# First raw-Bass version of the whole pre-LN block: layernorm, RoPE causal GQA attention, output projection and NVFP4 GELU MLP, with software-pipelined loops and hand-written semaphores

A Trainium2 kernel in raw Bass, reviewed for correctness before it was run.

## The reference

~~~python
import numpy as np
import jax
import jax.numpy as jnp
def _softmax(x, axis=-1):
    return jax.nn.softmax(x, axis=axis)
def _gelu(x):
    return jax.nn.gelu(x, approximate=True)
def _silu(x):
    return jax.nn.silu(x)
def _sigmoid(x):
    return jax.nn.sigmoid(x)
def _layernorm(x, axis=-1, eps=1e-05):
    m = jnp.mean(x, axis=axis, keepdims=True)
    v = jnp.var(x, axis=axis, keepdims=True)
    return (x - m) / jnp.sqrt(v + eps)
def _scatter_add(tgt, idx, src, axis=0):
    return tgt.at[idx].add(src)
def _segment_sum(src, seg, n):
    return jax.ops.segment_sum(src, seg, n)
kernel_name = 'mk_seq_preln_d1_jaxref_r4_9e2440'
def setup_inputs(seed: int=0):
    np.random.seed(seed)
    _w = jnp.asarray
    def _L0_attn_setup():
        import jax, jax.numpy as jnp
        import numpy as np
        B, T, D = (2, 512, 512)
        QH, KVH = (16, 4)
        HD = D // QH
        def rotate_half(x):
            d = x.shape[-1] // 2
            return jnp.concatenate([-x[..., d:], x[..., :d]], axis=-1)
        def rope_tables(head_dim, seq_len, theta=10000.0):
            freqs = 1.0 / theta ** (jnp.arange(0, head_dim, 2, dtype=jnp.float32) / head_dim)
            t = jnp.arange(seq_len, dtype=jnp.float32)
            ang = t[:, None] * freqs[None, :]
            cos = jnp.tile(jnp.cos(ang), (1, 2))
            sin = jnp.tile(jnp.sin(ang), (1, 2))
            return (cos, sin)
        def apply_rope(x, cos, sin):
            c = cos[None, None, :, :]
            s = sin[None, None, :, :]
            return x * c + rotate_half(x) * s
        key = jax.random.key(seed)
        kx, kq, kk, kv, ko = jax.random.split(key, 5)
        scale = D ** (-0.5)
        return {'x': jax.random.normal(kx, (B, T, D), dtype=jnp.float32), 'wq': jax.random.normal(kq, (D, D), dtype=jnp.float32) * scale, 'wk': jax.random.normal(kk, (D, KVH * HD), dtype=jnp.float32) * scale, 'wv': jax.random.normal(kv, (D, KVH * HD), dtype=jnp.float32) * scale, 'wo': jax.random.normal(ko, (D, D), dtype=jnp.float32) * scale}
    _L0_attn_in = _L0_attn_setup()
    def _L0_ffn_setup():
        import jax, jax.numpy as jnp
        import numpy as np
        BLOCK_SIZE = 32
        HIDDEN_SIZE = 512
        MLP_DIM = 4096
        NVFP4_LUT = jnp.array([0.0, 0.5, 1.0, 1.5, 2.0, 3.0, 4.0, 6.0, 0.0, -0.5, -1.0, -1.5, -2.0, -3.0, -4.0, -6.0], dtype=jnp.float32)
        def dequant_nvfp4(W_packed, scales, block=BLOCK_SIZE):
            N = W_packed.shape[0]
            low = W_packed & 15
            high = W_packed >> 4 & 15
            idx = jnp.stack([low, high], axis=-1).reshape(N, -1)
            vals = NVFP4_LUT[idx]
            K = vals.shape[1]
            vals = vals.reshape(N, K // block, block) * scales[:, :, None]
            return vals.reshape(N, K)
        key = jax.random.key(seed)
        ks = jax.random.split(key, 7)
        x = jax.random.normal(ks[0], (4, 32, HIDDEN_SIZE), dtype=jnp.float32)
        gate_W_packed = jax.random.randint(ks[1], (MLP_DIM, HIDDEN_SIZE // 2), 0, 64, dtype=jnp.int32)
        gate_scales = jax.random.uniform(ks[2], (MLP_DIM, HIDDEN_SIZE // BLOCK_SIZE), dtype=jnp.float32) * 0.1 + 0.001
        up_W_packed = jax.random.randint(ks[3], (MLP_DIM, HIDDEN_SIZE // 2), 0, 64, dtype=jnp.int32)
        up_scales = jax.random.uniform(ks[4], (MLP_DIM, HIDDEN_SIZE // BLOCK_SIZE), dtype=jnp.float32) * 0.1 + 0.001
        down_W_packed = jax.random.randint(ks[5], (HIDDEN_SIZE, MLP_DIM // 2), 0, 64, dtype=jnp.int32)
        down_scales = jax.random.uniform(ks[6], (HIDDEN_SIZE, MLP_DIM // BLOCK_SIZE), dtype=jnp.float32) * 0.1 + 0.001
        return {'x': x, 'gate_W_packed': gate_W_packed, 'gate_scales': gate_scales, 'up_W_packed': up_W_packed, 'up_scales': up_scales, 'down_W_packed': down_W_packed, 'down_scales': down_scales}
    _L0_ffn_in = _L0_ffn_setup()
    _d = {'L0_attn_x': _L0_attn_in['x'], 'L0_attn_wq': _L0_attn_in['wq'], 'L0_attn_wk': _L0_attn_in['wk'], 'L0_attn_wv': _L0_attn_in['wv'], 'L0_attn_wo': _L0_attn_in['wo'], 'L0_ffn_gate_W_packed': _L0_ffn_in['gate_W_packed'], 'L0_ffn_gate_scales': _L0_ffn_in['gate_scales'], 'L0_ffn_up_W_packed': _L0_ffn_in['up_W_packed'], 'L0_ffn_up_scales': _L0_ffn_in['up_scales'], 'L0_ffn_down_W_packed': _L0_ffn_in['down_W_packed'], 'L0_ffn_down_scales': _L0_ffn_in['down_scales']}
    _x0 = _d['L0_attn_x']
    _d['L0_attn_x'] = jax.random.normal(jax.random.fold_in(jax.random.key(seed), 1), (2, 1024, 512), dtype=_x0.dtype)
    del _x0
    return _d
def reference(L0_attn_x, L0_attn_wq, L0_attn_wk, L0_attn_wv, L0_attn_wo, L0_ffn_gate_W_packed, L0_ffn_gate_scales, L0_ffn_up_W_packed, L0_ffn_up_scales, L0_ffn_down_W_packed, L0_ffn_down_scales):
    def _L0_attn_ref(x, wq, wk, wv, wo):
        import jax, jax.numpy as jnp
        import numpy as np
        B, T, D = (2, 512, 512)
        QH, KVH = (16, 4)
        HD = D // QH
        def rotate_half(x):
            d = x.shape[-1] // 2
            return jnp.concatenate([-x[..., d:], x[..., :d]], axis=-1)
        def rope_tables(head_dim, seq_len, theta=10000.0):
            freqs = 1.0 / theta ** (jnp.arange(0, head_dim, 2, dtype=jnp.float32) / head_dim)
            t = jnp.arange(seq_len, dtype=jnp.float32)
            ang = t[:, None] * freqs[None, :]
            cos = jnp.tile(jnp.cos(ang), (1, 2))
            sin = jnp.tile(jnp.sin(ang), (1, 2))
            return (cos, sin)
        def apply_rope(x, cos, sin):
            c = cos[None, None, :, :]
            s = sin[None, None, :, :]
            return x * c + rotate_half(x) * s
        b, t, d = x.shape
        cos, sin = rope_tables(HD, t)
        q = (x @ wq).reshape(b, t, QH, HD).transpose(0, 2, 1, 3)
        k = (x @ wk).reshape(b, t, KVH, HD).transpose(0, 2, 1, 3)
        v = (x @ wv).reshape(b, t, KVH, HD).transpose(0, 2, 1, 3)
        q = apply_rope(q, cos, sin)
        k = apply_rope(k, cos, sin)
        g = QH // KVH
        k = jnp.repeat(k, g, axis=1)
        v = jnp.repeat(v, g, axis=1)
        attn = jnp.einsum('bhqd,bhkd->bhqk', q, k) / np.sqrt(HD)
        mask = jnp.triu(jnp.ones((t, t), dtype=bool), k=1)
        attn = jnp.where(mask[None, None], -jnp.inf, attn)
        attn = jax.nn.softmax(attn, axis=-1)
        out = jnp.einsum('bhqk,bhkd->bhqd', attn, v)
        out = out.transpose(0, 2, 1, 3).reshape(b, t, d)
        return out @ wo
    def _L0_ffn_ref(x, gate_W_packed, gate_scales, up_W_packed, up_scales, down_W_packed, down_scales):
        import jax, jax.numpy as jnp
        import numpy as np
        BLOCK_SIZE = 32
        HIDDEN_SIZE = 512
        MLP_DIM = 4096
        NVFP4_LUT = jnp.array([0.0, 0.5, 1.0, 1.5, 2.0, 3.0, 4.0, 6.0, 0.0, -0.5, -1.0, -1.5, -2.0, -3.0, -4.0, -6.0], dtype=jnp.float32)
        def dequant_nvfp4(W_packed, scales, block=BLOCK_SIZE):
            N = W_packed.shape[0]
            low = W_packed & 15
            high = W_packed >> 4 & 15
            idx = jnp.stack([low, high], axis=-1).reshape(N, -1)
            vals = NVFP4_LUT[idx]
            K = vals.shape[1]
            vals = vals.reshape(N, K // block, block) * scales[:, :, None]
            return vals.reshape(N, K)
        B, S, H = x.shape
        xt = x.reshape(B * S, H)
        Wg = dequant_nvfp4(gate_W_packed, gate_scales)
        Wu = dequant_nvfp4(up_W_packed, up_scales)
        Wd = dequant_nvfp4(down_W_packed, down_scales)
        gate = jnp.einsum('th,nh->tn', xt, Wg)
        up = jnp.einsum('th,nh->tn', xt, Wu)
        gelu = jnp.tanh(0.7978845608028654 * (gate + 0.044715 * gate ** 3)) * gate * 0.5 + gate * 0.5
        inter = gelu * up
        out = jnp.einsum('tn,hn->th', inter, Wd)
        return out.reshape(B, S, H)
    x = L0_attn_x
    x = x + _L0_attn_ref(_layernorm(x, axis=-1), L0_attn_wq, L0_attn_wk, L0_attn_wv, L0_attn_wo)
    x = x + _L0_ffn_ref(_layernorm(x, axis=-1), L0_ffn_gate_W_packed, L0_ffn_gate_scales, L0_ffn_up_W_packed, L0_ffn_up_scales, L0_ffn_down_W_packed, L0_ffn_down_scales)
    return x
_drawn_inputs = setup_inputs
def setup_inputs(seed=0):
    import zlib
    import numpy as np
    out = dict(_drawn_inputs(seed))
    spreads = {}
    factors = {}
    for name, (base, spread) in spreads.items():
        noise = np.random.default_rng([zlib.crc32(name.encode()), seed]).standard_normal(out[name].shape)
        drawn = base * np.exp(spread * noise) if base else spread * noise
        out[name] = jnp.asarray(drawn.astype(out[name].dtype))
    for name, factor in factors.items():
        out[name] = (out[name] * factor).astype(out[name].dtype)
    return out
~~~

## The kernel

A first version; none has passed the check yet.

The kernel runs the whole block on one core in four phases: QKV with RoPE, attention, output projection with the second layernorm, and the gated MLP. Each phase is a software pipeline across all engines, written with a `Slots` helper that peels a prologue and epilogue around a hardware loop. In the QKV, output projection and MLP matmuls, precision comes from splitting fp32 operands into fp32r high and low parts and multiplying three ways. FP4 codes are unpacked on chip through an fp8e5 bit pattern, and the first MLP weight group is unpacked ahead of the projection phase so that the MLP can start at once.

~~~python
from contextlib import ExitStack
import concourse.bass as bass
import numpy as np
from concourse import mybir
F32 = mybir.dt.float32
F32R = mybir.dt.float32r
BF16 = mybir.dt.bfloat16
FP8 = mybir.dt.float8e5
I32 = mybir.dt.int32
U32 = mybir.dt.uint32
ALU = mybir.AluOpType
ACT = mybir.ActivationFunctionType
AX_X = mybir.AxisListType.X
P = 128
B, T, D = 2, 1024, 512
HEADS, KV_HEADS, HD = 16, 4, 32
REP = HEADS // KV_HEADS
KV = KV_HEADS * HD
MLP, QBLOCK = 4096, 32
TILES = B * T // P
QT_TILES = T // P
DC = D // P
BANK = 512
EPS = 1e-5
MASKED = -1e30
GELU_C, GELU_A = 0.7978845608028654, 0.044715
GROUP = 2 * P
GROUPS = MLP // GROUP
CHUNKS = B * T // BANK
WORDS = D // 2 * GROUP // P
CODE_SCALE = float(2 ** 14)
class Slots:
    def __init__(self, count, period, first, lag):
        self.count, self.period, self.first, self.lag = count, period, first, lag
    def run(self, eng, emit):
        loops = (self.count - self.first) // self.period
        for j in range(self.first):
            emit(0, j)
        with eng.Fori(0, loops) as k:
            for j in range(self.first, self.first + self.period):
                emit(k, j)
        for j in range(self.first, self.count + self.lag - loops * self.period):
            emit(loops, j)
    def live(self, k, j):
        return not isinstance(k, int) or 0 <= self.period * k + j < self.count
def wait(eng, sem, value):
    if not isinstance(value, int) or value > 0:
        eng.wait_ge(sem, value)
def block_kernel(nc, x_in, wq_in, wk_in, wv_in, wo_in, rope_in, codes_in, scales_in, out):
    with ExitStack() as ctx:
        def sem(name):
            return ctx.enter_context(nc.semaphore(name))
        def in_scope(scope):
            return lambda name, cols, dt=F32: scope.enter_context(nc.sbuf_tensor(name, [P, cols], dt))
        sb = in_scope(ctx)
        x_res = sb("x_res", TILES * D)
        ident = sb("ident", P)
        ident_bf = sb("ident_bf", P, BF16)
        causal = sb("causal", P, BF16)
        stats = sb("stats", 2 * 6)
        mean_var = sb("mean_var", 4 * 2)
        var_eps = sb("var_eps", 4)
        rstd = sb("rstd", 4)
        minus_half = sb("minus_half", 1)
        xn = [sb(f"xn{r}", D) for r in range(2)]
        lhs_hi = [sb(f"lhs_hi{r}", D, F32R) for r in range(2)]
        lhs_lo = [sb(f"lhs_lo{r}", D, F32R) for r in range(2)]
        neg_max = sb("neg_max", 4)
        row_sum = sb("row_sum", 2 * REP)
        inv_sum = sb("inv_sum", REP)
        with ExitStack() as scope_c:
            sb = in_scope(scope_c)
            q_nat = sb("q_nat", KV_HEADS * TILES * P)
            wo_hi = sb("wo_hi", DC * D, F32R)
            wo_lo = sb("wo_lo", DC * D, F32R)
            with ExitStack() as scope_ab:
                sb = in_scope(scope_ab)
                v_nat = sb("v_nat", KV_HEADS * TILES * HD)
                k_stack = sb("k_stack", KV_HEADS * TILES * P, F32R)
                with ExitStack() as scope_a:
                    sb = in_scope(scope_a)
                    W = D + 2 * KV
                    w_raw = sb("w_raw", DC * W)
                    w_hi = sb("w_hi", DC * W, F32R)
                    w_lo = sb("w_lo", DC * W, F32R)
                    rope = sb("rope", TILES * 4 * HD)
                    qk_raw = [sb(f"qk_raw{r}", D + KV) for r in range(2)]
                    by_cos = [sb(f"by_cos{r}", D + KV) for r in range(2)]
                    by_sin = [sb(f"by_sin{r}", D + KV) for r in range(2)]
                    k_nat = [sb(f"k_nat{r}", KV) for r in range(2)]
                    k_parts = [sb(f"k_parts{r}", 4 * KV, F32R) for r in range(2)]
                sb = in_scope(scope_ab)
                wo_raw = sb("wo_raw", DC * D)
                probs = [sb(f"probs{r}", T) for r in range(4)]
                probs_t = [sb(f"probs_t{r}", BANK) for r in range(4)]
                q_parts = [sb(f"q_parts{r}", REP * 4 * HD, F32R) for r in range(2)]
                q_stack = [sb(f"q_stack{r}", REP * P, F32R) for r in range(2)]
                attn = [sb(f"attn{r}", D) for r in range(2)]
            with ExitStack() as scope_d:
                sb = in_scope(scope_d)
                xt_hi = sb("xt_hi", DC * B * T, F32R)
                xt_lo = sb("xt_lo", DC * B * T, F32R)
                wg_hi, wg_lo = [None, None], [None, None]
                wg_hi[0] = sb("wg_hi0", 6 * WORDS, F32R)
                wg_lo[0] = sb("wg_lo0", 6 * WORDS, F32R)
                codes = sb("codes", 3 * WORDS, I32)
                scales = sb("scales", 3 * WORDS)
                bits_a = sb("bits_a", WORDS, U32)
                bits_b = sb("bits_b", WORDS, U32)
                w_full = sb("w_full", 2 * WORDS)
        sb = in_scope(ctx)
        wg_hi[1] = sb("wg_hi1", 6 * WORDS, F32R)
        wg_lo[1] = sb("wg_lo1", 6 * WORDS, F32R)
        act_hi = [sb(f"act_hi{r}", BANK, F32R) for r in range(4)]
        act_lo = [sb(f"act_lo{r}", BANK, F32R) for r in range(4)]
        y_buf = [sb(f"y_buf{r}", BANK) for r in range(2)]
        psum = ctx.enter_context(nc.psum_tensor("psum", [P, 8 * BANK], F32))
        def bank(n, cols=BANK, at=0):
            return psum[:, n * BANK + at:n * BANK + at + cols]
        x_in_dma = [sem("x_in_dma0"), sem("x_in_dma1")]
        w_dma, rope_dma, wo_dma = sem("w_dma"), sem("rope_dma"), sem("wo_dma")
        consts = sem("consts")
        w_hi_done, w_lo_done = sem("w_hi_done"), sem("w_lo_done")
        wo_hi_done, wo_lo_done = sem("wo_hi_done"), sem("wo_lo_done")
        a_stats, a_mean, a_veps, a_rstd, a_xn = (sem("a_" + n) for n in ("stats", "mean", "veps", "rstd", "xn"))
        a_xt_ps, a_xt_hi, a_xt_lo = sem("a_xt_ps"), sem("a_xt_hi"), sem("a_xt_lo")
        a_qkv_ps, a_qkv_sb, a_rope, a_rotated, a_k_hi, a_k_parts, a_kt_ps, a_kt_sb = (sem("a_" + n) for n in (
            "qkv_ps", "qkv_sb", "rope", "rotated", "k_hi", "k_parts", "kt_ps", "kt_sb"))
        b_q_hi, b_q_parts, b_qt_ps, b_qt_sb = sem("b_q_hi"), sem("b_q_parts"), sem("b_qt_ps"), sem("b_qt_sb")
        b_scores, b_max, b_exp, b_pt_ps, b_pt_act, b_pt_dve, b_pv, b_inv, b_out = (sem("b_" + n) for n in (
            "scores", "max", "exp", "pt_ps", "pt_act", "pt_dve", "pv", "inv", "out"))
        c_attn, c_at_ps, c_at_hi, c_at_lo, c_proj, c_x, c_stats, c_mean, c_veps, c_rstd, c_xn, c_xt_ps, c_xt_hi, \
            c_xt_lo = (sem("c_" + n) for n in ("attn", "at_ps", "at_hi", "at_lo", "proj", "x", "stats", "mean",
                                               "veps", "rstd", "xn", "xt_ps", "xt_hi", "xt_lo"))
        codes_dma, scales_dma = sem("codes_dma"), sem("scales_dma")
        d_bits, d_w, d_w_hi, d_w_lo = sem("d_bits"), sem("d_w"), sem("d_w_hi"), sem("d_w_lo")
        d_gate, d_up, d_square, d_inner, d_tanh, d_gelu, d_y, d_y_hi, d_y_lo, d_down, d_acc = (
            sem("d_" + n) for n in ("gate", "up", "square", "inner", "tanh", "gelu", "y", "y_hi", "y_lo", "down",
                                    "acc"))
        out_dma = sem("out_dma")
        def wait_apart(eng, sem, value):
            wait(eng, sem, value)
            if not isinstance(value, int):
                reg = carrier[eng.engine]
                eng.reg_add(reg, reg, 0)
        carrier = {}
        def f32(ap):
            return ap.bitcast(F32)
        def by_g(ap, cols):
            return ap.rearrange("p (g c) -> p g c", g=KV_HEADS, c=cols)
        A = Slots(TILES, period=4, first=6, lag=4)
        def x_tile(t):
            return x_res[:, bass.ds(t * D, D)]
        PAIR_STEPS = QT_TILES * REP
        BS = Slots(KV_HEADS * B * PAIR_STEPS, period=PAIR_STEPS, first=8, lag=4)
        def step(k, j):
            s = j % PAIR_STEPS
            return k + j // PAIR_STEPS, s // REP, s % REP, PAIR_STEPS * k + j
        def n_parts(i):
            return -(-(i + 1) // 4)
        PAIR_PARTS = REP * sum(n_parts(i) for i in range(QT_TILES))
        def part(k, j, c=0):
            s = j % PAIR_STEPS
            before = sum(n_parts(r // REP) for r in range(s)) + c
            return PAIR_PARTS * (k + j // PAIR_STEPS) + before, before
        def evacuated(eng, k, j, c, ago):
            n, r = part(k, j, c)
            half = PAIR_PARTS // 2 * (k + j // PAIR_STEPS) + (r - ago) // 2 + 1
            wait(eng, b_pt_dve if (r - ago) % 2 else b_pt_act, half)
        C = Slots(TILES, period=2, first=6, lag=4)
        GROUP_ITEMS = CHUNKS * 2
        DS = Slots(GROUPS * GROUP_ITEMS, period=2 * GROUP_ITEMS, first=4, lag=2)
        PIECE_AT = {2: 0, 4: 1, 6: 2}
        def piece(k, j):
            if j % GROUP_ITEMS in PIECE_AT and DS.live(k, j + GROUP_ITEMS):
                m = PIECE_AT[j % GROUP_ITEMS]
                g = j // GROUP_ITEMS + 1
                return m, g % 2, 6 * k + 3 * g + m
            return None
        def columns(buf, m):
            return buf[:, m * 2 * WORDS:(m + 1) * 2 * WORDS]
        block = ctx.enter_context(nc.Block())
        @block.sync
        def _(sp):
            for u in range(TILES // 2):
                wait(sp, x_in_dma[u % 2], 16 * (u // 2))
                sp.dma_start(x_res[:, u * 2 * D:(u + 1) * 2 * D].rearrange("p (n d) -> p n d", n=2),
                             x_in[u * 2 * P:(u + 1) * 2 * P, :].rearrange("(n p) d -> p n d", p=P)
                             ).then_inc(x_in_dma[u % 2], 16)
            sp.wait_ge(a_kt_sb, TILES)
            sp.wait_ge(a_k_parts, TILES)
            sp.dma_start(wo_raw[:].rearrange("p (c n) -> p c n", c=DC),
                         wo_in.rearrange("(c p) n -> p c n", p=P)).then_inc(wo_dma, 16)
            sp.wait_ge(b_out, KV_HEADS * TILES)
            sp.wait_ge(wo_lo_done, 1)
            with sp.Fori(0, GROUPS) as g:
                sp.wait_ge(d_w, g * 3)
                sp.dma_start(codes[:], codes_in[bass.ds(g, 1), :, :].rearrange("g p w -> (g p) w")
                             ).then_inc(codes_dma, 16)
                sp.dma_start(scales[:], scales_in[bass.ds(g, 1), :, :].rearrange("g s w -> (g s) w").unsqueeze(1)
                             .broadcast_to([P // 16, 16, 3 * WORDS])).then_inc(scales_dma, 16)
            for j in range(CHUNKS):
                sp.wait_ge(d_acc, 4 * ((GROUPS - 1) * CHUNKS + j + 1))
                sp.dma_start(out[j * BANK:(j + 1) * BANK, :].rearrange("(n p) d -> p n d", p=P),
                             x_res[:, j * 4 * D:(j + 1) * 4 * D].rearrange("p (n d) -> p n d", n=4)
                             ).then_inc(out_dma, 16)
            sp.wait_ge(out_dma, 16 * CHUNKS)
        @block.gpsimd
        def _(pool):
            carrier[pool.engine] = pool.alloc_register("carrier")
            pool.reg_mov(carrier[pool.engine], 0)
            pool.memset(minus_half[:], -0.5).then_inc(consts, 1)
            pool.memset(ident[:], 0.0).then_inc(consts, 1)
            pool.memset(ident_bf[:], 0.0).then_inc(consts, 1)
            pool.memset(causal[:], 0.0).then_inc(consts, 1)
            pool.wait_ge(consts, 4)
            for m in (ident, ident_bf):
                pool.affine_select(out=m[:], in_=m[:], compare_op=ALU.not_equal, fill=1.0, base=0,
                                   pattern=[[-1, P]], channel_multiplier=1).then_inc(consts, 1)
            pool.affine_select(out=causal[:], in_=causal[:], compare_op=ALU.is_ge, fill=MASKED, base=0,
                               pattern=[[-1, P]], channel_multiplier=1).then_inc(consts, 1)
            def inverse_deviation(t, r, mean_sem, veps_sem, rstd_sem):
                wait_apart(pool, mean_sem, t + 1)
                pool.tensor_scalar(var_eps[:, r:r + 1], mean_var[:, 2 * r + 1:2 * r + 2], EPS, None,
                                   ALU.add).then_inc(veps_sem, 1)
                pool.wait_ge(veps_sem, t + 1)
                pool.tensor_tensor(rstd[:, r:r + 1], var_eps[:, r:r + 1], minus_half[:],
                                   ALU.pow).then_inc(rstd_sem, 1)
            def slot_a(k, j):
                t, r = A.period * k + j, j % 4
                if A.live(k, j):
                    inverse_deviation(t, r, a_mean, a_veps, a_rstd)
                if A.live(k, j - 3):
                    t, r = t - 3, (j - 3) % 2
                    wait_apart(pool, a_rope, t + 1)
                    wait_apart(pool, a_k_hi, t - 1)
                    cos, sin = (s[r][:].rearrange("p (h a d) -> p h a d", a=2, d=HD // 2) for s in (by_cos, by_sin))
                    q_out = q_nat[:].rearrange("p (g c) -> p g c", g=KV_HEADS)[:, :, bass.ds(t * P, P)]
                    k_out = k_nat[r][:].rearrange("p (h a d) -> p h a d", a=2, d=HD // 2)
                    for a in range(2):
                        pool.tensor_tensor(
                            q_out.rearrange("p g (h a d) -> p g h a d", a=2, d=HD // 2)[:, :, :, a, :],
                            cos[:, 0:HEADS, a, :].rearrange("p (g h) d -> p g h d", g=KV_HEADS),
                            sin[:, 0:HEADS, 1 - a, :].rearrange("p (g h) d -> p g h d", g=KV_HEADS), ALU.add)
                        rot = pool.tensor_tensor(k_out[:, :, a, :], cos[:, HEADS:, a, :], sin[:, HEADS:, 1 - a, :],
                                                 ALU.add)
                    rot.then_inc(a_rotated, 1)
                    wait_apart(pool, a_rotated, t + 1)
                    wait_apart(pool, a_kt_ps, t - 1)
                    parts = k_parts[r][:].rearrange("p (g s d) -> p g s d", g=KV_HEADS, s=4)
                    twice = k_nat[r][:].rearrange("p (g d) -> p g d", d=HD).unsqueeze(2).broadcast_to(
                        [P, KV_HEADS, 2, HD])
                    pool.tensor_copy(parts[:, :, 0:2, :], twice).then_inc(a_k_hi, 1)
                    pool.wait_ge(a_k_hi, t + 1)
                    pool.tensor_tensor(parts[:, :, 2:4, :], twice, f32(parts[:, :, 0:2, :]),
                                       ALU.subtract).then_inc(a_k_parts, 1)
            A.run(pool, slot_a)
            pool.wait_ge(a_kt_sb, TILES)
            units = Slots(KV_HEADS * TILES, period=2, first=2, lag=0)
            def unit(k, j):
                u, r = 2 * k + j, j % 2
                wait_apart(pool, b_qt_ps, u - 1)
                parts = q_parts[r][:].rearrange("p (h a s d) -> p h a s d", h=REP, a=2, s=2)
                twice = q_nat[:, bass.ds(u * P, P)].rearrange("p (h d) -> p h d", h=REP).unsqueeze(2).broadcast_to(
                    [P, REP, 2, HD])
                pool.tensor_copy(parts[:, :, :, 0, :], twice).then_inc(b_q_hi, 1)
                wait_apart(pool, b_q_hi, u + 1)
                pool.tensor_tensor(parts[:, :, :, 1, :], twice, f32(parts[:, :, :, 0, :]),
                                   ALU.subtract).then_inc(b_q_parts, 1)
            units.run(pool, unit)
            pool.wait_ge(b_out, KV_HEADS * TILES)
            def slot_c(k, j):
                t = 2 * k + j
                if C.live(k, j):
                    wait_apart(pool, c_at_ps, t - 1)
                    pool.tensor_copy(by_g(attn[j % 2][:], P),
                                     q_nat[:].rearrange("p (g c) -> p g c", g=KV_HEADS)[:, :, bass.ds(t * P, P)]
                                     ).then_inc(c_attn, 1)
                if C.live(k, j - 2):
                    inverse_deviation(t - 2, j % 2, c_mean, c_veps, c_rstd)
            C.run(pool, slot_c)
            def weights_low(m, buf, n):
                pool.wait_ge(d_w_hi, n + 1)
                pool.tensor_tensor(columns(wg_lo[buf], m), w_full[:], f32(columns(wg_hi[buf], m)),
                                   ALU.subtract).then_inc(d_w_lo, 1)
            for m in range(3):
                weights_low(m, 0, m)
            def slot_d(k, j):
                s = DS.period * k + j
                if p := piece(k, j):
                    weights_low(*p)
                if DS.live(k, j):
                    pool.wait_ge(d_y_hi, s + 1)
                    pool.tensor_tensor(act_lo[j % 4][:], y_buf[j % 2][:], f32(act_hi[j % 4][:]),
                                       ALU.subtract).then_inc(d_y_lo, 1)
            DS.run(pool, slot_d)
        @block.scalar
        def _(act):
            w3 = w_raw[:].rearrange("p (c n) -> p c n", c=DC)
            for src, at, n in ((wq_in, 0, D), (wk_in, D, KV), (wv_in, D + KV, KV)):
                act.dma_start(w3[:, :, at:at + n], src.rearrange("(c p) n -> p c n", p=P)).then_inc(w_dma, 16)
            for b in range(B):
                act.dma_start(rope[:].rearrange("p (b n c) -> p b n c", b=B, n=QT_TILES)[:, b],
                              rope_in.rearrange("(n p) c -> p n c", p=P)).then_inc(rope_dma, 16)
            act.wait_ge(w_dma, 48)
            act.activation(w_hi[:], w_raw[:], ACT.Copy).then_inc(w_hi_done, 1)
            def slot_a(k, j):
                t = A.period * k + j
                if A.live(k, j - 1):
                    r = (j - 1) % 2
                    act.wait_ge(a_xt_ps, t)
                    wait(act, a_qkv_ps, t - 2)
                    act.activation(lhs_hi[r][:], bank(r), ACT.Copy).then_inc(a_xt_hi, 1)
                if A.live(k, j - 4):
                    act.wait_ge(a_kt_ps, t - 3)
                    act.activation(by_g(k_stack[:], B * T)[:, :, bass.ds((t - 4) * P, P)],
                                   by_g(bank(6 + j % 2), P), ACT.Copy).then_inc(a_kt_sb, 1)
                if A.live(k, j - 2):
                    r = j % 2
                    act.wait_ge(a_qkv_ps, t - 1)
                    wait(act, a_rope, t - 3)
                    act.activation(by_g(v_nat[:], TILES * HD)[:, :, bass.ds((t - 2) * HD, HD)],
                                   by_g(bank(3 + 2 * r, KV, KV), HD), ACT.Copy)
                    act.activation(qk_raw[r][:], psum[:, (2 + 2 * r) * BANK:(2 + 2 * r) * BANK + D + KV],
                                   ACT.Copy).then_inc(a_qkv_sb, 1)
            A.run(act, slot_a)
            act.wait_ge(wo_dma, 16)
            act.activation(wo_hi[:], wo_raw[:], ACT.Copy).then_inc(wo_hi_done, 1)
            def queries_out(r, u):
                act.wait_ge(b_qt_ps, u + 1)
                wait(act, b_scores, REP * (u - 1))
                act.activation(q_stack[r][:], bank(7), ACT.Copy).then_inc(b_qt_sb, 1)
            queries_out(0, 0)
            def slot_b(k, j):
                if BS.live(k, j):
                    _, i, h, s = step(k, j)
                    keys = (i + 1) * P
                    u = QT_TILES * k + j // REP
                    act.wait_ge(b_max, s + 1)
                    if not isinstance(k, int) or s >= 4:
                        wait(act, b_pt_ps, part(k, j - 3)[0])
                    if h == 0:
                        wait(act, b_out, u - 1)
                    act.activation(probs[j % 4][:, 0:keys], psum[:, j % 2 * 2 * BANK:j % 2 * 2 * BANK + keys], ACT.Exp,
                                   bias=neg_max[:, j % 4:j % 4 + 1],
                                   accum_out=row_sum[:, (i % 2) * REP + h:(i % 2) * REP + h + 1]).then_inc(b_exp, 1)
                if BS.live(k, j - 2):
                    _, i, h, s = step(k, j - 2)
                    for c in range(n_parts(i)):
                        n, r = part(k, j - 2, c)
                        if r % 2 == 0:
                            cols = min(i + 1 - 4 * c, 4) * P
                            act.wait_ge(b_pt_ps, n + 1)
                            wait(act, b_pv, n - 3)
                            act.activation(probs_t[r % 4][:, 0:cols], bank(4, cols), ACT.Copy).then_inc(b_pt_act, 1)
                if j % REP == 1 and BS.live(k, j + 3):
                    queries_out((j + 3) // REP % 2, QT_TILES * k + (j + 3) // REP)
            BS.run(act, slot_b)
            def weights_high(m, buf, n):
                act.wait_ge(d_w, n + 1)
                act.activation(columns(wg_hi[buf], m), w_full[:], ACT.Copy).then_inc(d_w_hi, 1)
            for m in range(3):
                weights_high(m, 0, m)
            def slot_c(k, j):
                t = 2 * k + j
                if C.live(k, j - 1):
                    r = (j - 1) % 2
                    act.wait_ge(c_at_ps, t)
                    wait(act, c_proj, t - 2)
                    act.activation(lhs_hi[r][:], bank(r), ACT.Copy).then_inc(c_at_hi, 1)
                if C.live(k, j - 4):
                    act.wait_ge(c_xt_ps, t - 3)
                    act.activation(xt_hi[:].rearrange("p (c t) -> p c t", c=DC)[:, :, bass.ds((t - 4) * P, P)],
                                   bank(4 + j % 2).rearrange("p (c t) -> p c t", c=DC),
                                   ACT.Copy).then_inc(c_xt_hi, 1)
            C.run(act, slot_c)
            def slot_d(k, j):
                s = DS.period * k + j
                if DS.live(k, j):
                    y = y_buf[j % 2]
                    act.wait_ge(d_gate, s + 1)
                    wait(act, d_y_lo, s - 1)
                    act.activation(y[:], bank(j % 2), ACT.Square).then_inc(d_square, 1)
                    act.wait_ge(d_inner, s + 1)
                    act.activation(y[:], y[:], ACT.Tanh, scale=GELU_C * GELU_A).then_inc(d_tanh, 1)
                if p := piece(k, j):
                    wait(act, d_down, DS.period * k + j // GROUP_ITEMS * GROUP_ITEMS)
                    weights_high(*p)
                if DS.live(k, j):
                    act.wait_ge(d_y, s + 1)
                    wait(act, d_down, s - 3)
                    act.activation(act_hi[j % 4][:], y[:], ACT.Copy).then_inc(d_y_hi, 1)
            DS.run(act, slot_d)
        @block.vector
        def _(dve):
            carrier[dve.engine] = dve.alloc_register("carrier")
            dve.reg_mov(carrier[dve.engine], 0)
            def moments(t, r, r4, stats_sem, mean_sem):
                st = stats[:, 6 * r:6 * r + 6]
                dve.bn_stats(st, x_tile(t)).then_inc(stats_sem, 1)
                wait_apart(dve, stats_sem, t + 1)
                dve.bn_aggr(mean_var[:, 2 * r4:2 * r4 + 2], st).then_inc(mean_sem, 1)
            def normalise(t, r, r4, xn_sem):
                dve.tensor_scalar(xn[r][:], x_tile(t), mean_var[:, 2 * r4:2 * r4 + 1], rstd[:, r4:r4 + 1],
                                  ALU.subtract, ALU.mult).then_inc(xn_sem, 1)
            def slot_a(k, j):
                t = A.period * k + j
                if A.live(k, j):
                    wait_apart(dve, x_in_dma[j // 2 % 2], 16 * (k + j // 4 + 1))
                    moments(t, j % 2, j % 4, a_stats, a_mean)
                if j == 0 and isinstance(k, int) and k == 0:
                    dve.wait_ge(w_hi_done, 1)
                    dve.tensor_tensor(w_lo[:], w_raw[:], f32(w_hi[:]), ALU.subtract).then_inc(w_lo_done, 1)
                    dve.wait_ge(rope_dma, 32)
                if A.live(k, j - 1):
                    dve.wait_ge(a_rstd, t)
                    wait(dve, a_xt_ps, t - 2)
                    normalise(t - 1, (j - 1) % 2, (j - 1) % 4, a_xn)
                if A.live(k, j - 3):
                    r = (j - 3) % 2
                    dve.wait_ge(a_qkv_sb, t - 2)
                    wait(dve, a_rotated, t - 4)
                    for i, (at, n) in enumerate(((0, HEADS), (D, KV_HEADS))):
                        for which, dst in enumerate((by_cos[r], by_sin[r])):
                            table = rope[:, bass.ds((t - 3) * 4 * HD + (2 * i + which) * HD, HD)]
                            last = dve.tensor_tensor(
                                dst[:, at:at + n * HD].rearrange("p (h d) -> p h d", d=HD),
                                qk_raw[r][:, at:at + n * HD].rearrange("p (h d) -> p h d", d=HD),
                                table.unsqueeze(1).broadcast_to([P, n, HD]), ALU.mult)
                    last.then_inc(a_rope, 1)
                if A.live(k, j - 1):
                    r = (j - 1) % 2
                    dve.wait_ge(a_xt_hi, t)
                    dve.tensor_tensor(lhs_lo[r][:], bank(r), f32(lhs_hi[r][:]), ALU.subtract).then_inc(a_xt_lo, 1)
            A.run(dve, slot_a)
            dve.wait_ge(wo_hi_done, 1)
            dve.tensor_tensor(wo_lo[:], wo_raw[:], f32(wo_hi[:]), ALU.subtract).then_inc(wo_lo_done, 1)
            def slot_b(k, j):
                if BS.live(k, j):
                    _, i, h, s = step(k, j)
                    dve.wait_ge(b_scores, s + 1)
                    dve.tensor_reduce(neg_max[:, j % 4:j % 4 + 1],
                                      psum[:, j % 2 * 2 * BANK:j % 2 * 2 * BANK + (i + 1) * P],
                                      axis=AX_X, op=ALU.max, negate=True).then_inc(b_max, 1)
                if BS.live(k, j - 2):
                    _, i, h, s = step(k, j - 2)
                    for c in range(n_parts(i)):
                        n, r = part(k, j - 2, c)
                        if r % 2 == 1:
                            cols = min(i + 1 - 4 * c, 4) * P
                            dve.wait_ge(b_pt_ps, n + 1)
                            wait(dve, b_pv, n - 3)
                            dve.tensor_copy(probs_t[r % 4][:, 0:cols], bank(5, cols)).then_inc(b_pt_dve, 1)
                if j % REP == 3 and BS.live(k, j - 4):
                    _, i, h, s = step(k, j - 4)
                    u = QT_TILES * k + (j - 4) // REP
                    dve.wait_ge(b_pv, part(k, j - 3)[0])
                    dve.reciprocal(inv_sum[:], row_sum[:, (i % 2) * REP:(i % 2 + 1) * REP]).then_inc(b_inv, 1)
                    dve.wait_ge(b_inv, u + 1)
                    dve.tensor_tensor(q_nat[:, bass.ds(u * P, P)].rearrange("p (h d) -> p h d", d=HD),
                                      bank(6, P).rearrange("p (h d) -> p h d", d=HD),
                                      inv_sum[:].unsqueeze(2).broadcast_to([P, REP, HD]), ALU.mult
                                      ).then_inc(b_out, 1)
            BS.run(dve, slot_b)
            def unpack(m, n, group_count):
                if m == 0:
                    dve.wait_ge(codes_dma, group_count)
                    dve.wait_ge(scales_dma, group_count)
                words = codes[:, m * WORDS:(m + 1) * WORDS].bitcast(U32)
                dve.tensor_scalar(bits_a[:], words, 12, 0xF0000, ALU.logical_shift_left,
                                  ALU.bitwise_and).then_inc(d_bits, 1)
                dve.wait_ge(d_bits, 4 * n + 1)
                dve.scalar_tensor_tensor(bits_b[:], words, 0xF, bits_a[:], ALU.bitwise_and,
                                         ALU.bitwise_or).then_inc(d_bits, 1)
                dve.wait_ge(d_bits, 4 * n + 2)
                dve.scalar_tensor_tensor(bits_a[:], bits_b[:], 3, bits_b[:], ALU.logical_shift_left,
                                         ALU.bitwise_or).then_inc(d_bits, 1)
                dve.wait_ge(d_bits, 4 * n + 3)
                dve.tensor_scalar(bits_b[:], bits_a[:], 1, 0x008E008E, ALU.logical_shift_left,
                                  ALU.bitwise_and).then_inc(d_bits, 1)
                wait_apart(dve, d_bits, 4 * n + 4)
                wait_apart(dve, d_w_lo, n)
                value = bits_b[:].bitcast(FP8).rearrange("p (w b) -> p b w", b=4)
                for nibble in range(2):
                    last = dve.scalar_tensor_tensor(w_full[:, nibble * WORDS:(nibble + 1) * WORDS],
                                                    value[:, 2 * nibble, :], CODE_SCALE,
                                                    scales[:, m * WORDS:(m + 1) * WORDS], ALU.mult, ALU.mult)
                last.then_inc(d_w, 1)
            for m in range(3):
                unpack(m, m, 16)
            def slot_c(k, j):
                t = 2 * k + j
                if C.live(k, j - 1):
                    r = (j - 1) % 2
                    dve.wait_ge(c_at_hi, t)
                    dve.tensor_tensor(lhs_lo[r][:], bank(r), f32(lhs_hi[r][:]), ALU.subtract).then_inc(c_at_lo, 1)
                if C.live(k, j - 3):
                    dve.wait_ge(c_rstd, t - 2)
                    wait(dve, c_xt_ps, t - 4)
                    normalise(t - 3, (j - 3) % 2, (j - 3) % 2, c_xn)
                if C.live(k, j - 4):
                    dve.wait_ge(c_xt_hi, t - 3)
                    dst, hi = (b[:].rearrange("p (c t) -> p c t", c=DC)[:, :, bass.ds((t - 4) * P, P)]
                               for b in (xt_lo, xt_hi))
                    dve.tensor_tensor(dst, bank(4 + j % 2).rearrange("p (c t) -> p c t", c=DC), f32(hi),
                                      ALU.subtract).then_inc(c_xt_lo, 1)
                if C.live(k, j - 2):
                    dve.wait_ge(c_proj, t - 1)
                    dve.tensor_tensor(x_tile(t - 2), x_tile(t - 2), bank(2 + j % 2), ALU.add).then_inc(c_x, 1)
                    wait_apart(dve, c_x, t - 1)
                    moments(t - 2, j % 2, j % 2, c_stats, c_mean)
            C.run(dve, slot_c)
            def slot_d(k, j):
                s = DS.period * k + j
                y, gate, up = y_buf[j % 2], bank(j % 2), bank(2 + j % 2)
                if DS.live(k, j):
                    dve.wait_ge(d_square, s + 1)
                    dve.scalar_tensor_tensor(y[:], y[:], 1.0 / GELU_A, gate, ALU.add, ALU.mult).then_inc(d_inner, 1)
                if p := piece(k, j):
                    m, buf, n = p
                    unpack(m, n, 16 * (2 * k + j // GROUP_ITEMS + 2))
                if DS.live(k, j):
                    dve.wait_ge(d_tanh, s + 1)
                    dve.scalar_tensor_tensor(y[:], y[:], 1.0, gate, ALU.add, ALU.mult).then_inc(d_gelu, 1)
                    dve.wait_ge(d_gelu, s + 1)
                    dve.wait_ge(d_up, s + 1)
                    dve.scalar_tensor_tensor(y[:], y[:], 0.5, up, ALU.mult, ALU.mult).then_inc(d_y, 1)
                if j % 2 == 1 and DS.live(k, j - 2):
                    dve.wait_ge(d_down, s - 1)
                    for n in range(4):
                        tile = (j - 2) // 2 % CHUNKS * 4 + n
                        x = x_res[:, tile * D:(tile + 1) * D]
                        dve.tensor_tensor(x, x, bank(4 + n), ALU.add).then_inc(d_acc, 1)
            DS.run(dve, slot_d)
        @block.tensor
        def _(pe):
            pe.wait_ge(consts, 7)
            pe.wait_ge(w_lo_done, 1)
            def split_product(dst, lhs, rhs, first=True, last=True, n=DC):
                for c in range(n):
                    for q, (a, b) in enumerate(((0, 0), (0, 1), (1, 0))):
                        mm = pe.matmul(dst, lhs(a, c), rhs(b, c), start=first and c == 0 and q == 0,
                                       stop=last and c == n - 1 and q == 2)
                return mm
            def slot_a(k, j):
                t = A.period * k + j
                if A.live(k, j - 1):
                    r = (j - 1) % 2
                    pe.wait_ge(a_xn, t)
                    wait(pe, a_xt_lo, t - 2)
                    for c in range(DC):
                        tr = pe.transpose(bank(r, P, c * P), xn[r][:, c * P:(c + 1) * P], ident[:])
                    tr.then_inc(a_xt_ps, 1)
                if A.live(k, j - 2):
                    r = j % 2
                    pe.wait_ge(a_xt_hi, t - 1)
                    pe.wait_ge(a_xt_lo, t - 1)
                    wait(pe, a_qkv_sb, t - 3)
                    for dst, at, n in ((bank(2 + 2 * r), 0, D), (bank(3 + 2 * r, 2 * KV), D, 2 * KV)):
                        mm = split_product(
                            dst, lambda a, c: (lhs_hi, lhs_lo)[a][r][:, c * P:(c + 1) * P],
                            lambda b, c: (w_hi, w_lo)[b][:, c * W + at:c * W + at + n])
                    mm.then_inc(a_qkv_ps, 1)
                if A.live(k, j - 4):
                    r = j % 2
                    pe.wait_ge(a_k_parts, t - 3)
                    wait(pe, a_kt_sb, t - 5)
                    for g in range(KV_HEADS):
                        tr = pe.transpose(bank(6 + r, P, g * P), f32(k_parts[r][:, g * P:(g + 1) * P]), ident[:])
                    tr.then_inc(a_kt_ps, 1)
            A.run(pe, slot_a)
            pe.wait_ge(a_kt_sb, TILES)
            def queries(r, u):
                pe.wait_ge(b_q_parts, u + 1)
                wait(pe, b_qt_sb, u)
                for h in range(REP):
                    tr = pe.transpose(bank(7, P, h * P), f32(q_parts[r][:, h * P:(h + 1) * P]), ident[:])
                tr.then_inc(b_qt_ps, 1)
            queries(0, 0)
            def slot_b(k, j):
                if BS.live(k, j):
                    pair, i, h, s = step(k, j)
                    keys = (i + 1) * P
                    if h == 0:
                        pe.wait_ge(b_qt_sb, QT_TILES * k + j // REP + 1)
                    wait(pe, b_exp, s - 1)
                    lhs = q_stack[i % 2][:, h * P:(h + 1) * P]
                    for at in range(0, keys, BANK):
                        n = min(keys - at, BANK)
                        diagonal = at + n == keys
                        pe.matmul(bank(j % 2 * 2 + at // BANK, n), lhs,
                                  k_stack[:, bass.ds(pair * T + at, n)], start=True, stop=not diagonal)
                        if diagonal:
                            mm = pe.matmul(bank(j % 2 * 2 + at // BANK, P, n - P), ident_bf[:], causal[:],
                                           start=False, stop=True)
                    mm.then_inc(b_scores, 1)
                if j % REP == 1 and BS.live(k, j + 3):
                    queries((j + 3) // REP % 2, QT_TILES * k + (j + 3) // REP)
                if BS.live(k, j - 2):
                    pair, i, h, s = step(k, j - 2)
                    pe.wait_ge(b_exp, s + 1)
                    for c in range(n_parts(i)):
                        n, r = part(k, j - 2, c)
                        evacuated(pe, k, j - 2, c, 2)
                        for kb in range(4 * c, min(4 * c + 4, i + 1)):
                            tr = pe.transpose(bank(4 + r % 2, P, kb % 4 * P),
                                              probs[(j - 2) % 4][:, kb * P:(kb + 1) * P], ident[:])
                        tr.then_inc(b_pt_ps, 1)
                if BS.live(k, j - 3):
                    pair, i, h, s = step(k, j - 3)
                    if h == 0:
                        wait(pe, b_out, QT_TILES * k + (j - 3) // REP)
                    for c in range(n_parts(i)):
                        n, r = part(k, j - 3, c)
                        evacuated(pe, k, j - 3, c, 0)
                        for kb in range(4 * c, min(4 * c + 4, i + 1)):
                            mm = pe.matmul(bank(6, HD, h * HD), probs_t[r % 4][:, kb % 4 * P:(kb % 4 + 1) * P],
                                           v_nat[:, bass.ds(pair * QT_TILES * HD + kb * HD, HD)],
                                           start=h == 0 and kb == 0, stop=h == REP - 1 and kb == i,
                                           skip_group_check=True)
                        mm.then_inc(b_pv, 1)
            BS.run(pe, slot_b)
            pe.wait_ge(wo_lo_done, 1)
            pe.wait_ge(b_out, KV_HEADS * TILES)
            def slot_c(k, j):
                t = 2 * k + j
                if C.live(k, j - 1):
                    r = (j - 1) % 2
                    pe.wait_ge(c_attn, t)
                    wait(pe, c_at_lo, t - 2)
                    for c in range(DC):
                        tr = pe.transpose(bank(r, P, c * P), attn[r][:, c * P:(c + 1) * P], ident[:])
                    tr.then_inc(c_at_ps, 1)
                if C.live(k, j - 2):
                    r = j % 2
                    pe.wait_ge(c_at_hi, t - 1)
                    pe.wait_ge(c_at_lo, t - 1)
                    wait(pe, c_x, t - 3)
                    mm = split_product(bank(2 + r), lambda a, c: (lhs_hi, lhs_lo)[a][r][:, c * P:(c + 1) * P],
                                       lambda b, c: (wo_hi, wo_lo)[b][:, c * D:(c + 1) * D])
                    mm.then_inc(c_proj, 1)
                if C.live(k, j - 4):
                    r = j % 2
                    pe.wait_ge(c_xn, t - 3)
                    wait(pe, c_xt_lo, t - 5)
                    for c in range(DC):
                        half, parity = c // 2, c % 2
                        tr = pe.transpose(bank(4 + r, P, c * P),
                                          xn[r][:, half * 2 * P + parity:(half + 1) * 2 * P:2], ident[:])
                    tr.then_inc(c_xt_ps, 1)
            C.run(pe, slot_c)
            pe.wait_ge(c_xt_lo, TILES)
            def slot_d(k, j):
                s = DS.period * k + j
                if DS.live(k, j):
                    g, chunk, half = j // GROUP_ITEMS, j // 2 % CHUNKS, j % 2
                    wait(pe, d_y, s - 1)
                    for m, done in ((0, d_gate), (1, d_up)):
                        if j % GROUP_ITEMS == 0:
                            pe.wait_ge(d_w_lo, 6 * k + 3 * g + m + 1)
                        split_product(
                            bank(2 * m + j % 2),
                            lambda a, c: columns((wg_hi, wg_lo)[a][g % 2], m)[
                                :, c % 2 * WORDS + c // 2 * GROUP + half * P:
                                c % 2 * WORDS + c // 2 * GROUP + (half + 1) * P],
                            lambda b, c: (xt_hi, xt_lo)[b][:, c * B * T + chunk * BANK:
                                                           c * B * T + (chunk + 1) * BANK]).then_inc(done, 1)
                if DS.live(k, j - 2):
                    i = j - 2
                    g, half = i // GROUP_ITEMS, i % 2
                    if i % GROUP_ITEMS == 0:
                        pe.wait_ge(d_w_lo, 6 * k + 3 * g + 3)
                    pe.wait_ge(d_y_hi, s - 1)
                    pe.wait_ge(d_y_lo, s - 1)
                    for n in range(4):
                        if half == 0:
                            wait(pe, d_acc, 4 * (DS.period // 2 * k + i // 2 - 1) + n + 1)
                        mm = split_product(
                            bank(4 + n), lambda a, c: (act_hi, act_lo)[a][i % 4][:, n * P:(n + 1) * P],
                            lambda b, c: columns((wg_hi, wg_lo)[b][g % 2], 2)[:, half * WORDS:(half + 1) * WORDS],
                            first=half == 0, last=half == 1, n=1)
                    mm.then_inc(d_down, 1)
            DS.run(pe, slot_d)
def rope_tables():
    freqs = (1.0 / np.float32(10000.0) ** (np.arange(0, HD, 2, dtype=np.float32) / np.float32(HD))).astype(np.float32)
    angle = np.arange(T, dtype=np.float32)[:, None] * freqs[None, :]
    cos, sin = np.cos(angle), np.sin(angle)
    q = np.concatenate([cos, cos, sin, -sin], axis=1)
    return np.concatenate([q, q / np.float32(np.sqrt(HD))], axis=1).astype(np.float32)
def kernel(**inputs):
    import concourse.bacc as bacc
    from concourse.bass_utils import run_bass_kernel_spmd
    a = {n.split("_", 1)[1]: np.asarray(v) for n, v in inputs.items()}
    pair, blocks = P, GROUP // QBLOCK
    codes, scales = [], []
    for n in ("gate", "up"):
        w = a[f"ffn_{n}_W_packed"].reshape(GROUPS, pair, 2, 2, P)
        codes.append(w.transpose(0, 4, 3, 2, 1).reshape(GROUPS, P, WORDS))
        s = a[f"ffn_{n}_scales"].reshape(GROUPS, pair, 2, 2, blocks)
        scales.append(s.transpose(0, 4, 3, 2, 1).reshape(GROUPS, blocks, WORDS))
    codes.append(a["ffn_down_W_packed"].reshape(D, GROUPS, P).transpose(1, 2, 0))
    scales.append(a["ffn_down_scales"].reshape(D, GROUPS, blocks).transpose(1, 2, 0))
    arrays = {
        "x": a["attn_x"].reshape(B * T, D), "wq": a["attn_wq"], "wk": a["attn_wk"], "wv": a["attn_wv"],
        "wo": a["attn_wo"], "rope": rope_tables(),
        "codes": np.concatenate(codes, axis=2), "scales": np.concatenate(scales, axis=2),
    }
    arrays = {n: np.ascontiguousarray(v) for n, v in arrays.items()}
    nc = bacc.Bacc("TRN2", target_bir_lowering=False, num_devices=1)
    args = [nc.dram_tensor(f"in_{n}", v.shape, mybir.dt.from_np(v.dtype), kind="ExternalInput").ap()
            for n, v in arrays.items()]
    out = nc.dram_tensor("out", (B * T, D), F32, kind="ExternalOutput").ap()
    block_kernel(nc, *args, out)
    r = run_bass_kernel_spmd(nc, [{f"in_{n}": v for n, v in arrays.items()}], core_ids=[0])
    return r.results[0]["out"].reshape(B, T, D)
~~~

## The check

The check is the build for the chip, then a run in the instruction-level simulator with its race detector on. The run must end, and the outputs must be finite and agree with the reference within bounds. The ways it can end:

A. it passes
B. a data race: two accesses to the same memory (SBUF, PSUM or DRAM) that nothing orders, a PSUM bank conflict among them
C. a semaphore race: a wait that different increments can meet, or an increment or clear that is not ordered with a wait and can change what the wait sees
D. deadlock or hang: instructions wait on each other for ever, whether the build finds the cycle, the simulator stops, or the run times out
E. NaN or inf turns up in an output or on the way
F. wrong values: finite, but they differ from the reference by more than the check allows
G. a read of memory that was never written or still holds another tile's data, or an access out of bounds
H. the build refuses the kernel: no space, an operand or instruction that the hardware rules do not allow, or a check of the builder such as low-precision accumulation
I. the chip stops the program with an error

## The review, before the run

**SBUF space.** The permanent tensors take about 46 KB per partition and `scope_c` 48 KiB. The phase A peak is about 202,000 bytes and the `scope_d` peak about 206,000. Both fit the roughly 208 KiB that the Trainium skill's SBUF page gives as usable.

**Overlays.**
- `attn` lies in `scope_ab`, is live in phase C, and shares bytes with `wg_lo[0]` columns m=1. Pool writes those columns only after `C.run`, whose last `c_mean` wait implies the last `c_at_ps`. Safe.
- `wg_hi[0]` covers `probs_t` and `q_parts`. The chain `b_out` 64, codes DMA, `d_w` orders it.
- `wg_hi[1]`, `wg_lo[1]` and `act_hi` cover `q_nat`, but are written only in phase D.

**Phase A.** 6 prologue slots, 2 trips of 4, then j=6..11 with k=2 give t=0..19. Each reuse wait has the right lag:
- `a_xt_ps` t-2 for `xn`
- `a_qkv_ps` t-2 for `lhs_hi`
- `a_qkv_sb` t-3 for banks 2 to 5
- `a_kt_sb` t-5 for banks 6 and 7

The cross-engine order closes without a cycle.

**Phase B.** 8 + 7·32 + 28 slots cover steps 0..255 plus the lag. `PAIR_PARTS` is 48, so the parities of `r` and `n` agree, and `evacuated` gives 24 per pair at the boundary. `b_pv` n-3 refers to work no later than step s-4, which PE finishes in its previous slot. Bank 6 uses one `start` for four disjoint column ranges, the idiom that the skill's PSUM page allows. Safe.

**Layouts and numerics.** RoPE signs, the 1/sqrt(32) on k, the hi/lo stacking, the even/odd feature transpose and the mask `0x8E` with 2^14 all check out.

**MLP weight prefetch: the least trusted place.** `w_full` is one buffer. DVE fills it in `unpack`, ACT reads it in `weights_high`, and Pool reads it in `weights_low`. DVE guards reuse with `wait_apart(dve, d_w_lo, n)`. Only `weights_low` increments `d_w_lo`.

Program order around phase C:
- DVE: `for m in range(3): unpack(m, m, 16)`, then `C.run(dve, slot_c)`.
- ACT: `for m in range(3): weights_high(m, 0, m)`, then `C.run(act, slot_c)`.
- Pool: `C.run(pool, slot_c)`, then `for m in range(3): weights_low(m, 0, m)`.

With numbers:
1. `unpack(0, 0, 16)` skips its reuse wait because n=0, and raises `d_w` to 1. ACT's first `weights_high` raises `d_w_hi` to 1.
2. `unpack(1, 1, 16)` does its four bit operations, then waits for `d_w_lo` ≥ 1, which is still 0. ACT waits in its second `weights_high` for `d_w` ≥ 2.
3. Pool enters `slot_c` and copies tiles 0 and 1 to `attn`. At t=2 PE has raised `c_at_ps`, so Pool copies tile 2 and calls `inverse_deviation(0, ...)`, which waits for `c_mean` ≥ 1.
4. `c_mean` comes only from `moments` in DVE's `slot_c`, behind the blocked `unpack`.
5. PE at t=2 waits for `c_at_hi` ≥ 1, which ACT issues only in `slot_c`.
6. SP waits for `d_w` ≥ 3 before the second group.

DVE waits for Pool's post-C code, and Pool waits for DVE's C code. No other increment can break the cycle. It does not depend on timing, since the two wait values and both program orders are fixed. The `attn` overlay is what keeps Pool's m=1 write after phase C, so the single `w_full` cannot carry three pieces across that phase.

**Phase D.** In steady state unpack, high and low sit in the same slot on each engine, so the `w_full` handshake works there.

**Build risk.** The scales DMA pairs a [128, 1536] destination with an [8, 16, 1536] broadcast source. A strict shape check would refuse it. The mixed fp32r and bf16 accumulation group is a smaller doubt.

Chances: A 2%, B 4%, C 2%, D 79%, E 1%, F 2%, G 1%, H 8%, I 1%.

Forecast: D

## The result

The version deadlocked.

~~~text
DeadlockException: Deadlock detected!
simulate(): machine quiescent with 26 timeline(s) still parked — deadlock:
  core 0 I-1459: parked on SemWait { wait: SyncWait { sync_type: semaphore, id: 156, ant_name: Some("d_w"), wait_mode: sem_ge_imm, wait_value: Some(2), wait_reg: None }, receive_overhead_ns: 8 }
  core 0 I-1461: parked on DeviceAcquire { device: Engine { engine: Activation, component: WAIT_STAGE }, role: OTHER, parts: DeviceParts { mask: 65535, mode: 0 } }
  core 0 I-1463: parked on DeviceAcquire { device: Engine { engine: Activation, component: WAIT_STAGE }, role: OTHER, parts: DeviceParts { mask: 65535, mode: 0 } }
  core 0 I-1465: parked on DeviceAcquire { device: Engine { engine: Activation, component: WAIT_STAGE }, role: OTHER, parts: DeviceParts { mask: 65535, mode: 0 } }
  core 0 I-1467: parked on DeviceAcquire { device: Engine { engine: Activation, component: WAIT_STAGE }, role: OTHER, parts: DeviceParts { mask: 65535, mode: 0 } }
  core 0 I-2789: parked on SemWait { wait: SyncWait { sync_type: semaphore, id: 158, ant_name: Some("d_w_lo"), wait_mode: sem_ge_imm, wait_value: Some(1), wait_reg: None }, receive_overhead_ns: 7 }
  core 0 I-2790: parked on DeviceAcquire { device: Engine { engine: DVE, component: WAIT_STAGE }, role: OTHER, parts: DeviceParts { mask: 65535, mode: 0 } }
  core 0 I-2791: parked on DeviceAcquire { device: Engine { engine: DVE, component: WAIT_STAGE }, role: OTHER, parts: DeviceParts { mask: 65535, mode: 0 } }
  core 0 I-2793: parked on DeviceAcquire { device: Engine { engine: DVE, component: WAIT_STAGE }, role: OTHER, parts: DeviceParts { mask: 65535, mode: 0 } }
  core 0 I-2795: parked on DeviceAcquire { device: Engine { engine: DVE, component: WAIT_STAGE }, role: OTHER, parts: DeviceParts { mask: 65535, mode: 0 } }
  core 0 I-2797: parked on DeviceAcquire { device: Engine { engine: DVE, component: WAIT_STAGE }, role: OTHER, parts: DeviceParts { mask: 65535, mode: 0 } }
  core 0 I-2799: parked on DeviceAcquire { device: Engine { engine: DVE, component: WAIT_STAGE }, role: OTHER, parts: DeviceParts { mask: 65535, mode: 0 } }
  core 0 I-442: parked on SemWait { wait: SyncWait { sync_type: semaphore, id: 146, ant_name: Some("c_mean"), wait_mode: sem_ge_imm, wait_value: Some(1), wait_reg: None }, receive_overhead_ns: 35 }
  core 0 I-444: parked on DeviceAcquire { device: Engine { engine: Pool, component: WAIT_STAGE }, role: OTHER, parts: DeviceParts { mask: 65535, mode: 0 } }
  core 0 I-446: parked on DeviceAcquire { device: Engine { engine: Pool, component: WAIT_STAGE }, role: OTHER, parts: DeviceParts { mask: 65535, mode: 0 } }
[cut]
~~~

## The repair

A later version passed the same check. Against the failing version:

~~~diff
--- before.py
+++ after.py
@@ -73,6 +73,7 @@
             q_nat = sb("q_nat", KV_HEADS * TILES * P)
             wo_hi = sb("wo_hi", DC * D, F32R)
             wo_lo = sb("wo_lo", DC * D, F32R)
+            attn = [sb(f"attn{r}", D) for r in range(2)]
             with ExitStack() as scope_ab:
                 sb = in_scope(scope_ab)
                 v_nat = sb("v_nat", KV_HEADS * TILES * HD)
@@ -95,7 +96,6 @@
                 probs_t = [sb(f"probs_t{r}", BANK) for r in range(4)]
                 q_parts = [sb(f"q_parts{r}", REP * 4 * HD, F32R) for r in range(2)]
                 q_stack = [sb(f"q_stack{r}", REP * P, F32R) for r in range(2)]
-                attn = [sb(f"attn{r}", D) for r in range(2)]
             with ExitStack() as scope_d:
                 sb = in_scope(scope_d)
                 xt_hi = sb("xt_hi", DC * B * T, F32R)
@@ -138,12 +138,12 @@
             sem("d_" + n) for n in ("gate", "up", "square", "inner", "tanh", "gelu", "y", "y_hi", "y_lo", "down",
                                     "acc"))
         out_dma = sem("out_dma")
+        waits_of_pool, waits_of_dve = sem("waits_of_pool"), sem("waits_of_dve")
+        passed = {}
         def wait_apart(eng, sem, value):
             wait(eng, sem, value)
             if not isinstance(value, int):
-                reg = carrier[eng.engine]
-                eng.reg_add(reg, reg, 0)
-        carrier = {}
+                eng.sem_inc(passed[eng.engine])
         def f32(ap):
             return ap.bitcast(F32)
         def by_g(ap, cols):
@@ -207,8 +207,7 @@
             sp.wait_ge(out_dma, 16 * CHUNKS)
         @block.gpsimd
         def _(pool):
-            carrier[pool.engine] = pool.alloc_register("carrier")
-            pool.reg_mov(carrier[pool.engine], 0)
+            passed[pool.engine] = waits_of_pool
             pool.memset(minus_half[:], -0.5).then_inc(consts, 1)
             pool.memset(ident[:], 0.0).then_inc(consts, 1)
             pool.memset(ident_bf[:], 0.0).then_inc(consts, 1)
@@ -269,6 +268,12 @@
                                    ALU.subtract).then_inc(b_q_parts, 1)
             units.run(pool, unit)
             pool.wait_ge(b_out, KV_HEADS * TILES)
+            def weights_low(m, buf, n):
+                pool.wait_ge(d_w_hi, n + 1)
+                pool.tensor_tensor(columns(wg_lo[buf], m), w_full[:], f32(columns(wg_hi[buf], m)),
+                                   ALU.subtract).then_inc(d_w_lo, 1)
+            for m in range(3):
+                weights_low(m, 0, m)
             def slot_c(k, j):
                 t = 2 * k + j
                 if C.live(k, j):
@@ -279,12 +284,6 @@
                 if C.live(k, j - 2):
                     inverse_deviation(t - 2, j % 2, c_mean, c_veps, c_rstd)
             C.run(pool, slot_c)
-            def weights_low(m, buf, n):
-                pool.wait_ge(d_w_hi, n + 1)
-                pool.tensor_tensor(columns(wg_lo[buf], m), w_full[:], f32(columns(wg_hi[buf], m)),
-                                   ALU.subtract).then_inc(d_w_lo, 1)
-            for m in range(3):
-                weights_low(m, 0, m)
             def slot_d(k, j):
                 s = DS.period * k + j
                 if p := piece(k, j):
@@ -393,8 +392,7 @@
             DS.run(act, slot_d)
         @block.vector
         def _(dve):
-            carrier[dve.engine] = dve.alloc_register("carrier")
-            dve.reg_mov(carrier[dve.engine], 0)
+            passed[dve.engine] = waits_of_dve
             def moments(t, r, r4, stats_sem, mean_sem):
                 st = stats[:, 6 * r:6 * r + 6]
                 dve.bn_stats(st, x_tile(t)).then_inc(stats_sem, 1)
~~~

## Which parts matter

Each of these was run through the same check:

- only the part of the repair at lines 76 to 76 (from `with ExitStack() as scope_ab:`) of the failing version: was refused by the build ("ValueError: Tensor name 'attn0' already used (TensorDebugInfo(tensor_name='attn0', format='NC', shape=VecI64([128, 512]))) /   line 714, in kernel: block_kernel(nc, *args, out) /   line 99, in block_kernel: attn = [sb(f"attn{r}", D) for r in range(2)]")
- only the part of the repair at lines 272 to 272 (from `def slot_c(k, j):`) of the failing version: failed with a data race ("RaceCondition: Single-core race (core 0) / READ(wg_lo0) without proper synchronization with prior op WRITE(wg_lo0) which is Pool instruction #320, but this READ is only synchronized with Pool instructions through #319. / Prior Instruction I-521 :  PL TensorTensor wait:S[d_w_hi]>=1 out=[dt.float32r@wg_lo0_set:[[3072, 128], [1, 1024]]] in=[dt.float32@w_full_set:[[1024, 128], [1, 1024]], dt.float32@wg_hi0_set:[[3072, 128], [1, 1024]]] op=AluOpType.subtract  update:S[d_w_lo]++1")
- the repair without its part at lines 98 to 98 (from `attn = [sb(f"attn{r}", D) for r in range(2)]`) of the failing version: was refused by the build ("ValueError: Tensor name 'attn0' already used (TensorDebugInfo(tensor_name='attn0', format='NC', shape=VecI64([128, 512]))) /   line 712, in kernel: block_kernel(nc, *args, out) /   line 99, in block_kernel: attn = [sb(f"attn{r}", D) for r in range(2)]")

## Why

**The fault.** `w_full` is a single buffer. DVE fills it in `unpack`, ACT reads it in `weights_high`, and Pool reads it in `weights_low`. DVE refills it only after `wait_apart(dve, d_w_lo, n)`, and only `weights_low` increments `d_w_lo`.

**Positions in code order.** On DVE, `unpack(m, m, 16)` for three pieces stands before `C.run(dve, slot_c)`. On ACT, the three `weights_high(m, 0, m)` calls stand before `C.run(act, slot_c)`. On Pool, the three `weights_low(m, 0, m)` calls stand after `C.run(pool, slot_c)`.

**Order of events.**
1. `unpack(0, 0, 16)` needs no `d_w_lo`, because n is 0. It raises `d_w` to 1.
2. ACT's first `weights_high` raises `d_w_hi` to 1. Its second waits for `d_w` ≥ 2.
3. `unpack(1, 1, 16)` waits for `d_w_lo` ≥ 1. The increment that would meet it stands behind Pool's `C.run`.
4. In Pool's `slot_c` at j=2, `inverse_deviation(t - 2, ...)` handles t=0 and waits for `c_mean` ≥ 1. That increment is in `moments` within DVE's `slot_c`, behind the parked `unpack`.

DVE waits for Pool, Pool waits for DVE, and ACT waits for DVE. The message shows these three values: `d_w` 2, `d_w_lo` 1 and `c_mean` 1. The `SemWait` lines name no engine. The code and the `WAIT_STAGE` lines after each place them on Activation, DVE and Pool. The rest of the list is cut.

**What removes it.** The repair moves `weights_low` and its three calls before Pool's `slot_c`. Pool then frees `w_full` without any phase C result. This is a cure, since the cycle loses its Pool edge.

The run with only the insertion at line 272 kept the old calls too, so Pool's program held all three pieces twice. It reported a race instead of a deadlock. The write it names is `I-521`, waiting for `d_w_hi` ≥ 1, which is piece 0. By the code, 7 + 128 + 128 + 3 + 48 = 314 tensor instructions of Pool precede the second copy of piece 0, and only 263 precede the first. Number #320 therefore fits the second copy, though the few extra counts are not identified. PE's wait for `d_w_lo` ≥ 1 is already met by the first copy, so its read of `wg_lo0` is unordered with the second write. Pool thus got past phase C, and the deletion of the old calls is also required. The reader's identity is inferred from the code.

**The `attn` lines.** Without padding, old `attn` starts 81,920 bytes into `scope_ab` and ends at 86,016. `wg_lo0` starts 77,824 bytes into `scope_d`, at the same base, so its piece 1 covers exactly those bytes. Once piece 1 is written before phase C, the copies into `attn` would destroy it. Moving `attn` to `scope_c` removes the overlap. No run isolates this: the two runs with only one of the `attn` edits were refused for the duplicate name `attn0`. Moving the calls with `attn` left in place was not run.

**The rest.** The change from `reg_add` on a carrier to `sem_inc` plays no part in this deadlock. The parked waits have constant values, so that branch of `wait_apart` emits nothing for them. Whether the check needs that change is not settled, because no run separates it.

## On a chip

The kernel would hang on a chip as well: DVE's wait for `d_w_lo` and Pool's wait for `c_mean` form a cycle fixed by program order and constant values, with no other increment to break it, and ACT waits behind DVE. This rests on the code, and on the Trainium skill's page "Debugging Trainium Hangs", which lists an unsatisfiable set of semaphore waits among the causes of hangs. No chip run is shown.

## The review in hindsight

The review was right in both cause and letter. The deciding step was listing the three program orders around phase C side by side, then walking the second piece with numbers: "`unpack(1, 1, 16)` does its four bit operations, then waits for `d_w_lo` ≥ 1, which is still 0", against Pool's wait for `c_mean` ≥ 1. Those two values and ACT's `d_w` ≥ 2 are the ones the tool printed.

It also saw that `attn` shares bytes with piece 1 of `wg_lo[0]`, which explains why the repair moves `attn` together with the calls.

One sentence holds for the overlay as printed and not beyond it: "so the single `w_full` cannot carry three pieces across that phase". The repaired version removes the overlay, keeps a single `w_full` and unpacks all three pieces before phase C. The obstacle was the position of Pool's calls, with the overlay as the reason they could not simply move.

The doubts about the scales DMA and the mixed fp32r and bf16 accumulation are closed, as far as this check goes, by the later pass, since the repair leaves those lines unchanged.

## What to carry to other kernels

When work is prefetched across a phase boundary through one shared buffer, write down for every engine whether its part stands before or after the next phase. The step that frees the buffer must not stand behind a wait on an engine that is waiting for the free. When such a step moves earlier, recheck which tensors, still to be read or written, share bytes with its output, and remove the old calls: in the run that kept both sets, the first set's increments met the reader's wait, so nothing ordered its read with the second set's write.
